# A change to a kernel

A Trainium2 kernel in raw Bass for eight cores. Each change is traced through the code before it is run; then its result is given, and at the end why.

## The inputs

From the reference program:

~~~python
kernel_name = 'mk_adaln_d1_jaxref_r8_c58ec4'
~~~

The reference program's inputs, by name, type and shape, before any split over the cores:

~~~text
L0_attn_x: float32 [8, 512, 128]
L0_attn_wq: float32 [1024, 128]
L0_attn_wk: float32 [1024, 128]
L0_attn_wv: float32 [1024, 128]
L0_attn_wo: float32 [128, 1024]
L0_ffn_g_shared: float32 [128]
L0_ffn_W1_s: float32 [2, 128, 512]
L0_ffn_b1_s: float32 [2, 512]
L0_ffn_W2_s: float32 [2, 512, 128]
L0_ffn_b2_s: float32 [2, 128]
L0_ffn_g_routed: float32 [128]
L0_ffn_W1_r: float32 [8, 128, 512]
L0_ffn_b1_r: float32 [8, 512]
L0_ffn_W2_r: float32 [8, 512, 128]
L0_ffn_b2_r: float32 [8, 128]
L0_ffn_centroids: float32 [128, 8]
L0_c: float32 [8, 128]
L0_wmod: float32 [128, 768]
~~~

## The kernel

This version passes the check below. Parts that the changes do not touch are left out, as marked.

~~~python
from contextlib import ExitStack
import concourse.bass as bass
from concourse import mybir
F32 = mybir.dt.float32
F32R = mybir.dt.float32r
ACT = mybir.ActivationFunctionType
ALU = mybir.AluOpType
AX = mybir.AxisListType
CORES = 8
P = 128
SEQ, C = 512, 128
CHUNKS, DH = 16, 64
PAIRS = CHUNKS // 2
GT = SEQ // CHUNKS
NPOS = GT * CHUNKS
GROUPS = SEQ // GT
QUADS, GQ = SEQ // P, P // GT
IT = NPOS // P
KQ = GQ * IT
TILES = QUADS * KQ
E_S, E_R, HID = 2, 8, 512
E = E_S + E_R
HT = HID // P
TOPK = 2
EPS_LN = 1e-5
EPS_RMS = float(2.0 ** -23)
EULER = 2.718281828459045
RING_S, RING_T, RING_P = 3, 2, 6
RING_H, RING_G, RING_Y, RING_W = 2, 4, 5, 2
EARLY = 7
T_LAG = 5
QK_AT, V_AT, Y_AT = ((1, 3, 8, 11), (0, 3, 8, 11), (0, 3, 8, 11)), ((6, 14), (6, 14), (6, 14)), (12, 14, 15, 15)
QK_OUT, QK_LO, V_OUT = 0, 1, 0
PV_AT = (13, 13, 13, 13, 17, 17, 17, 17)
O_AT = 18
TAIL, LAST_TAIL = 32, 77
LAST_PV, LAST_O, LAST_Y = (69, 73), 74, 77
LAST = 97
HALF_SEQ = SEQ // 2
E_HALVED = 6
HALF_TWO = (0, HALF_SEQ)
UNITS = ([(e, h, t, HALF_SEQ) for t in HALF_TWO for e in range(E_HALVED) for h in range(HT)]
         + [(e, h, 0, SEQ) for e in range(E_HALVED, E - 1) for h in range(HT)]
         + [(E - 1, h, t, HALF_SEQ) for t in HALF_TWO for h in range(HT)])
NU, NA = len(UNITS), E_HALVED * HT
MOD_AT, MOD_STEP, WARM, KEEP_WARM = 2, 2, 6, 1
SPLIT_PLAN = ((9, 33), (34, 38), (39, 43), (44, 45), (46, 48), (49, 51), (52, 53), (54, 56), (68, 73), (82, 83), (84, 88))
SPLIT_SLOTS = [k for first, last in SPLIT_PLAN for k in range(first, last)]
COPY_BEHIND = (1, 2, 5)
FIRST_V_AT, X_AT, Z_AT = (2, 5), 2, 10
GAINS_AT, CENT_AT = (9, 11, 13, 15, 18, 20, 23, 25), 17
A_AT = (66, 67, 69, 72, 74, 76, 76, 77, 77, 77, 78, 78, 78, 79, 79, 79, 82, 82, 82, 82, 85, 85, 87, 88, 89, 90, 91,
        91, 94, 94, 94, 95, 96)
ROUTE_STEP = 13
W2_LAG, END = 4, 9
GATES_AT = 31
SUMS = 1 + E_R
SUM_AT = (34, 48, 51, 52, 53, 56, 63, 64, 69, 71)
FRONT_AT, BACK_AT = (68, 69), 72
ACC_AT = (51, 53, 56, 58, 59)
def end_of(n):
    e = min(n + 1, E - 1)
    return max(u for u in range(NU) if UNITS[u][0] == e and (n != SUMS - 1 or UNITS[u][2] == 0))
def sum_of(e):
    return max(0, e - E_S + 1)
def chain(eng, sem):
    seen = [0]
    def link(ins):
        seen[0] += 1
        ins.then_inc(sem, 1)
        eng.wait_ge(sem, seen[0])
    return link
def program(nc, dram):
    with ExitStack() as ctx:
        sem = lambda name: ctx.enter_context(nc.semaphore(name))
        sb = lambda name, shape, dt=F32: ctx.enter_context(nc.sbuf_tensor("t_" + name, shape, dt))
        psum = lambda name: ctx.enter_context(nc.psum_tensor(name, [P, 512], F32))
        ident, lower = sb("ident", [P, P]), sb("lower", [P, E_R, E_R])
        x, hT, hTq = sb("x", [P, QUADS, C]), sb("hT", [P, QUADS, P]), sb("hTq", [P, QUADS, P])
        mod = sb("mod", [P, 4, C])
        modT = sb("modT", [P, 3])
        unH, unL = sb("unH", [P, SEQ], F32R), sb("unL", [P, SEQ], F32R)
        wq, wk, wv, wo = (sb(name, [P, CHUNKS * DH]) for name in ("wq", "wk", "wv", "wo"))
        raw = sb("raw", [P, RING_W, 2, HID])
        b1, b2T, cent, g2 = sb("b1", [P, E * HT]), sb("b2T", [P, E]), sb("cent", [P, E_R]), sb("g2", [P, 2])
# ... lines 86 to 88 left out
        cT, ec = sb("cT", [P, 1]), sb("ec", [P, 1])
        wmod = raw[:].rearrange("p r k n -> p (r k n)")[:, 0:6 * C]
        stats, mv, rstd = sb("stats", [P, 6]), sb("mv", [P, QUADS, 2]), sb("rstd", [P, QUADS])
        sign, signT = sb("sign", [P, 2, C]), sb("signT", [P, 1])
        Q, KH, KL = (sb(name, [P, 2, GQ, NPOS], F32R) for name in ("Q", "KH", "KL"))
        V = sb("V", [P, 2, GQ, IT, DH])
        prob = sb("prob", [P, RING_P, NPOS])
        PT = sb("PT", [P, GQ, IT, NPOS])
        O = sb("O", [P, PAIRS, P])
        nmax, den, rden = (sb(name, [P, RING_P]) for name in ("nmax", "den", "rden"))
        xq, uq, unq, gu = (sb(name, [P, C]) for name in ("xq", "uq", "unq", "gu"))
        sq, scB = unq, gu
        mv2, rstd2, ms, rr, inv = sb("mv2", [P, 2]), sb("rstd2", [P, 1]), sb("ms", [P, 1]), sb("rr", [P, 1]), sb("inv", [P, 1])
        euler, minus_half = sb("euler", [P, E_R]), sb("minus_half", [P, 1])
        neg_logit, score = sb("neg_logit", [P, QUADS, E_R]), sb("score", [P, QUADS, E_R])
        total, rank, gate = sb("total", [P, 1]), sb("rank", [P, E_R]), sb("gate", [P, QUADS, E_R])
        higher, same = sb("higher", [P, E_R, E_R]), sb("same", [P, E_R, E_R])
        gT = sb("gT", [P, SEQ])
        gates = nc.dram_tensor("gates", (E_R, SEQ), F32, kind="Internal").ap()
        GH, GL = KH[:, 1], KL[:, 1]
        acc = PT[:, 3, 3, :]
        def part(n):
            return PT[:, n // IT, n % IT, :]
        w_late = (Q[:, 0], KH[:, 0], KL[:, 0])
        W_PARTS = ("w1H", "w1L", "w2H", "w2L")
        def weights(name, e):
            return w_early[name][:, e, :] if e < EARLY else w_late[e - EARLY][:, W_PARTS.index(name), :]
        bank_s = [psum("bank_s%d" % i) for i in range(RING_S)]
        bank_t = [psum("bank_t%d" % i) for i in range(RING_T)]
        bank_o, bank_qkv, bank_yu = psum("bank_o"), psum("bank_qkv"), psum("bank_yu")
        VW = IT * DH
        ps_y, ps_u = bank_yu[:, 0:C], bank_yu[:, C:2 * C]
        first_k, first_q = (bank_s[0], bank_s[1], bank_s[2], bank_qkv), (bank_yu, bank_o)
        first_v = (bank_t[1][:, 0:VW], bank_t[1][:, VW:2 * VW], bank_o[:, 0:VW], bank_o[:, VW:2 * VW])
        ps_mod, ps_modT, ps_z = bank_yu, bank_t[1][:, 0:2 * P], (bank_t[0], bank_t[0], bank_o, bank_o)
        bank_h, bank_y = (bank_s[0], bank_s[1]), (bank_t[0], bank_t[1], bank_o, bank_s[2], bank_qkv)
        bank_x, bank_back = bank_yu, (bank_yu, bank_t[0])
        c_loaded, small_loaded = sem("c_loaded"), sem("small_loaded")
        wmod_loaded = [sem("wmod_loaded%d" % i) for i in range(2)]
        x_loaded = [sem("x_loaded%d" % q) for q in range(QUADS)]
        wk_loaded = [sem("wk_loaded%d" % i) for i in range(2)]
        wq_loaded, hq_ready, wv_loaded, wo_loaded = sem("wq_loaded"), sem("hq_ready"), sem("wv_loaded"), sem("wo_loaded")
        expert_loaded = [sem("expert_loaded%d" % i) for i in range(RING_W)]
        const_ready, zero_ready, exp_c, silu_ready, modT_done, modT_ready, mod_done, mod_out, wo_ready = map(sem, (
            "const_ready", "zero_ready", "exp_c", "silu_ready", "modT_done", "modT_ready", "mod_done", "mod_out", "wo_ready"))
        mv_ready, rstd_ready, z_ready, zT_done, h_ready = map(sem, (
            "mv_ready", "rstd_ready", "z_ready", "zT_done", "h_ready"))
        first_k_done, qk_done, part_hi, part_lo, k_copied, v_done, first_v_ready, v_ready = map(sem, (
            "first_k_done", "qk_done", "part_hi", "part_lo", "k_copied", "v_done", "first_v_ready", "v_ready"))
        s_done, max_done, exp_done, rden_done, p_scaled, t_done, t_out, pv_done, o_dve, o_act, y_done = map(sem, (
            "s_done", "max_done", "exp_done", "rden_done", "p_scaled", "t_done", "t_out", "pv_done", "o_dve", "o_act",
            "y_done"))
        x_new, mv2_ready, rstd2_ready, u_ready, ms_ready, rr_ready, un_ready, x_out = map(sem, (
            "x_new", "mv2_ready", "rstd2_ready", "u_ready", "ms_ready", "rr_ready", "un_ready", "x_out"))
        unT_done, un_hi, un_lo, logit_done, logit_out, score_exp, cent_ready = map(sem, (
            "unT_done", "un_hi", "un_lo", "logit_done", "logit_out", "score_exp", "cent_ready"))
        w_split, h_done, g_ready, g_hi, g_lo, w2_done, y_gated, acc_done = map(sem, (
            "w_split", "h_done", "g_ready", "g_hi", "g_lo", "w2_done", "y_gated", "acc_done"))
        gate_ready, gT_done, gT_out, gate_out, back_done, res_ready, stored = map(sem, (
            "gate_ready", "gT_done", "gT_out", "gate_out", "back_done", "res_ready", "stored"))
        gates_stored, gate_loaded = sem("gates_stored"), [sem("gate_loaded%d" % i) for i in range(2)]
        dve_chain, pool_chain = sem("dve_chain"), sem("pool_chain")
        HALF = (slice(0, DH), slice(DH, P))
        def wait(eng, s, count):
            if count > 0:
                eng.wait_ge(s, count)
        def by_group(rows, bank):
            return bank[rows, :].rearrange("p (c g t) -> p c g t", c=4, g=GQ)
        def into_groups(buf, rows, par, half, odd):
            v = buf[rows, par, :, :].rearrange("p g (c o t) -> p o c g t", o=2, t=GT)
            return v[:, odd, 4 * half:4 * half + 4]
        def o_half(m, p, odd):
            slot = (2 * p + m) % GQ
            return (O[HALF[odd], :, slot * GT:(slot + 1) * GT],
                    bank_o[HALF[m], :].rearrange("p (c o t) -> p o c t", o=2, t=GT)[:, odd])
        def qk_bank(quad, f):
            return first_q[f - 2] if quad == 0 else bank_qkv
        def v_bank(quad, slot):
            return first_v[slot] if quad == 0 else bank_qkv[:, slot % 2 * VW:(slot % 2 + 1) * VW]
        def tail_quad(k, offset):
            if k == LAST_TAIL + offset:
                return QUADS - 1
            q, r = divmod(k - TAIL - offset, KQ)
            return q if r == 0 and 0 <= q < QUADS - 1 else None
        def out_pair(k):
            if k == LAST_O:
                return GROUPS // 2 - 1
            p, r = divmod(k - O_AT, 8)
            return p if r == 0 and 0 <= p < GROUPS // 2 - 1 else None
        def units_at(k):
            return [u for u, at in enumerate(A_AT) if at == k]
        def y_bank(s, t0):
            return bank_y[(s + (s == SUMS - 1 and t0 > 0)) % RING_Y]
        def g_buffer(u):
            return prob[:, (TILES + u % RING_G) % RING_P, 0:UNITS[u][3]]
        LATE_UNITS = range(len(A_AT), NU + END)
        def pe_qk(pe, quad, f):
            w, half = (wk, wq)[f // 2], f % 2
            if quad == 0:
                pe.wait_ge(wq_loaded, 16)
            else:
                if quad > 1 or f > 1:
                    pe.wait_ge(v_ready, GQ * (quad - 1) + f - f % 2)
                if f % 2:
                    pe.wait_ge(part_lo, 2 * (4 * quad + f))
            pe.wait_ge(*((h_ready, quad + 1) if f < 2 else (hq_ready, quad + 1)))
            for c in range(4):
                pair = 4 * half + c
                mm = pe.matmul(qk_bank(quad, f)[:, c * P:(c + 1) * P], w[:, pair * P:(pair + 1) * P], (hT, hTq)[f // 2][:, quad, :],
                               start=True, stop=True)
            mm.then_inc(qk_done, 1)
        def pe_first_k(pe, n):
            half, odd = divmod(n, 2)
            if odd == 0:
                pe.wait_ge(wk_loaded[half], 16)
            pe.wait_ge(h_ready, 1)
            for c in range(4):
                chunk = 2 * (4 * half + c) + odd
                for m in range(2):
                    mm = pe.matmul(first_k[n][HALF[m], c * P:(c + 1) * P], wk[:, chunk * DH:(chunk + 1) * DH],
                                   hT[:, 0, :], start=True, stop=True, tile_position=(0, m * DH))
            mm.then_inc(first_k_done, 1)
        def pe_v(pe, quad, slot):
            if quad == 0 and slot == 0:
                pe.wait_ge(wv_loaded, 16)
            if quad == 0 and slot == 2:
                pe.wait_ge(part_lo, 8)
            if quad and slot % 2 == 0:
                pe.wait_ge(part_lo, 2 * (4 * quad + slot) + 4)
            rows = wv[:].rearrange("p (a c d) -> p c a d", c=4, d=DH)
            for c in range(4):
                mm = pe.matmul(v_bank(quad, slot)[c * GT:(c + 1) * GT, :], hT[:, quad, slot * GT:(slot + 1) * GT],
                               rows[:, c], start=True, stop=True, tile_position=(0, c * GT))
            mm.then_inc(v_done, 1)
        def pe_score(pe, k):
            if k < TILES:
                quad, kq = divmod(k, KQ)
                par, slot, i = quad % 2, kq // IT, k % IT
                if k == 0:
                    pe.wait_ge(part_lo, 6)
                if k == 2:
                    pe.wait_ge(part_lo, 8)
                if quad and kq == 0:
                    pe.wait_ge(part_lo, 8 * (quad + 1))
                    pe.wait_ge(k_copied, 64 * quad)
                wait(pe, exp_done, k - RING_S + 1)
                for part in (KH, KL):
                    mm = pe.matmul(bank_s[k % RING_S][:], Q[:, par, slot, i * P:(i + 1) * P], part[:, par, slot, :],
                                   start=(part is KH), stop=(part is KL))
                mm.then_inc(s_done, 1)
        def pe_turn(pe, k):
            kt = k - T_LAG
            if 0 <= kt < TILES:
# ... lines 242 to 247 left out
                for a in range(IT):
                    mm = pe.transpose(bank_t[kt % RING_T][:, a * P:(a + 1) * P],
                                      prob[:, kt % RING_P, a * P:(a + 1) * P], ident[:])
                mm.then_inc(t_done, 1)
        def pe_values(pe, k):
            quad, kq = divmod(k, KQ)
            if quad + 1 < QUADS and kq in V_AT[quad]:
                for slot in range(2):
                    pe_v(pe, quad + 1, 2 * V_AT[quad].index(kq) + slot)
        def pe_products(pe, k):
            for j, at in enumerate(PV_AT):
                p, r = divmod(k - at, 8)
                if r == 0 and 0 <= p < GROUPS // 2 - 1:
                    pe_pv(pe, p, j)
                if k == LAST_PV[j // IT]:
                    pe_pv(pe, GROUPS // 2 - 1, j)
        def pe_project(pe, k):
            quad, kq = divmod(k, KQ)
            if quad + 1 < QUADS and kq in QK_AT[quad]:
                pe_qk(pe, quad + 1, QK_AT[quad].index(kq))
        def pe_out(pe, k):
# ... lines 269 to 301 left out
        def pe_slot(pe, k):
            pe_values(pe, k)
            pe_score(pe, k)
            pe_turn(pe, k)
            pe_out(pe, k)
            pe_project(pe, k)
            pe_products(pe, k)
            pe_tail(pe, k)
            for u in units_at(k):
                pe_unit(pe, u)
        def pe_pv(pe, p, j):
            half, a = divmod(j, IT)
            cols = slice(half * NPOS // 2, (half + 1) * NPOS // 2)
            if a == 0:
                pe.wait_ge(t_out, 8 * p + IT + 2 * (half + 1))
            if j == 0:
                pe.wait_ge(*((v_ready, 2 * p + 2 - GQ) if p > 1 else (first_v_ready, GQ)))
                pe.wait_ge(h_ready, QUADS)
                wait(pe, o_dve, 2 * p)
                wait(pe, o_act, 2 * p)
# ... lines 322 to 327 left out
        def pe_unit(pe, u):
            if u < NU:
# ... lines 330 to 335 left out
                if u == NA:
                    pe.wait_ge(un_lo, QUADS)
                wait(pe, g_ready, u - RING_H + 1)
                for n_pass, (w, un) in enumerate((("w1H", unH), ("w1H", unL), ("w1L", unH))):
# ... lines 340 to 342 left out
                if u == GATES_AT:
                    pe.wait_ge(gate_ready, QUADS)
                    for q in range(QUADS):
                        mm = pe.transpose(bank_x[0:E_R, q * P:(q + 1) * P], gate[:, q, :], ident[:])
# ... lines 347 to 370 left out
        BACK_ROWS = (acc, part(SUMS - 3), part(SUMS - 2), part(SUMS - 1))
        def back_at(q):
            return bank_back[q // 2][:, q % 2 * P:(q % 2 + 1) * P]
        def pe_back(pe, half, rows):
            for n in rows:
                if n == 0:
# ... lines 377 to 382 left out
                if n == 3:
                    pe.wait_ge(y_gated, SUMS + half)
                for q in range(2 * half, 2 * half + 2):
                    mm = pe.matmul(back_at(q), BACK_ROWS[n][:, q * P:(q + 1) * P], ident[:],
                                   start=(n == 0 and q % 2 == 0), stop=(n == 3), is_transpose=True, skip_group_check=True)
                if n == 3:
                    mm.then_inc(back_done, 1)
        def act_qk(act, quad, f):
            for odd in range(2):
                act.wait_ge(qk_done, 4 * quad + f - 1)
                act.activation(into_groups((KH, Q)[f // 2], HALF[0], quad % 2, f % 2, odd),
                               by_group(HALF[odd], qk_bank(quad, f)), ACT.Copy).then_inc(part_hi, 1)
        def act_score(act, k):
            if k < TILES:
                act.wait_ge(max_done, k + 1)
                wait(act, t_done, k - RING_P + 1)
                r = k % RING_P
                act.activation(prob[:, r, :], bank_s[k % RING_S][:], ACT.Exp, bias=nmax[:, r:r + 1],
                               accum_out=den[:, r:r + 1]).then_inc(exp_done, 1)
        def act_project(act, k):
            quad, kq = divmod(k - QK_OUT, KQ)
            if 0 <= quad and quad + 1 < QUADS and kq in QK_AT[quad]:
                act_qk(act, quad + 1, QK_AT[quad].index(kq))
        def act_turn(act, k):
            kt = k - T_LAG
            if 0 <= kt < TILES:
                g, i = divmod(kt, IT)
                act.wait_ge(t_done, kt + 1)
                if i == 0:
                    wait(act, pv_done, g // 2 - 1)
                act.activation(PT[:, g % GQ, :, i * P:(i + 1) * P],
                               bank_t[kt % RING_T][:].rearrange("p (a q) -> p a q", a=IT), ACT.Copy).then_inc(t_out, 1)
        def act_out(act, k):
            p = out_pair(k)
            if p is not None:
                act.wait_ge(pv_done, p + 1)
                wait(act, y_done, p // 2)
                for odd in range(2):
                    o, sums = o_half(1, p, odd)
                    act.activation(o, sums, ACT.Copy).then_inc(o_act, 1)
        def act_first_k(act, n):
            act.wait_ge(first_k_done, n + 1)
            act.activation(into_groups(KH, slice(0, P), 0, *divmod(n, 2)), by_group(slice(0, P), first_k[n]), ACT.Copy
                           ).then_inc(part_hi, 1)
        def act_first_v(act, slot):
            act.wait_ge(v_done, slot - slot % 2 + 2)
            act.activation(V[:, 0, slot, :, :], v_bank(0, slot).rearrange("p (a d) -> p a d", d=DH), ACT.Copy
                           ).then_inc(first_v_ready, 1)
        def act_slot(act, k):
            act_out(act, k)
            act_turn(act, k)
            act_project(act, k)
            act_score(act, k)
            quad = tail_quad(k, 3)
            if quad is not None:
                act.wait_ge(u_ready, quad + 1)
                act.activation(sq[:], uq[:], ACT.Square, accum_out=ms[:]).then_inc(ms_ready, 1)
            quad = tail_quad(k, 7)
            if quad is not None:
                act.wait_ge(unT_done, quad + 1)
                act.activation(unH[:, quad * P:(quad + 1) * P], ps_u, ACT.Copy).then_inc(un_hi, 1)
            if k == TILES + 1:
                act.preload_act_table_set("gelu_and_others")
            for u in units_at(k):
                act_unit(act, u)
        def act_unit(act, u):
            if u < NU:
                n, (e, h) = UNITS[u][3], UNITS[u][:2]
                if u < RING_G:
                    act.wait_ge(t_done, TILES - RING_P + u + 1)
                act.wait_ge(h_done, u + 1)
                wait(act, g_lo, u - RING_G + 1)
                b = e * HT + h
                act.activation(g_buffer(u), bank_h[u % RING_H][:, 0:n], ACT.Gelu, bias=b1[:, b:b + 1]
                               ).then_inc(g_ready, 1)
            v = u - 1
            if 0 <= v < NU:
                n = UNITS[v][3]
                if v == 0:
                    act.wait_ge(s_done, TILES)
                wait(act, w2_done, v - RING_G + 1)
                act.wait_ge(g_ready, v + 1)
                act.activation(GH[:, v % RING_G, 0:n], g_buffer(v), ACT.Copy).then_inc(g_hi, 1)
            if u == GATES_AT + 1:
                act.wait_ge(gT_done, 1)
                act.activation(gT[0:E_R, :], bank_x[0:E_R, :], ACT.Copy).then_inc(gT_out, 1)
        def dve_qk(dve, quad, f, odd):
            dve.wait_ge(part_hi, 2 * (4 * quad + f) + odd + 1)
            hi, lo = ((KH, KL), (Q, Q))[f // 2]
            dve.tensor_tensor(into_groups(lo, HALF[f // 2], quad % 2, f % 2, odd), by_group(HALF[odd], qk_bank(quad, f)),
                              into_groups(hi, HALF[0], quad % 2, f % 2, odd), ALU.subtract).then_inc(part_lo, 1)
        def dve_first_k(dve, n):
            dve.wait_ge(part_hi, n + 1)
            dve.tensor_tensor(into_groups(KL, slice(0, P), 0, *divmod(n, 2)), by_group(slice(0, P), first_k[n]),
                              into_groups(KH, slice(0, P), 0, *divmod(n, 2)), ALU.subtract).then_inc(part_lo, 1)
        def dve_v(dve, quad, slot):
            dve.wait_ge(v_done, GQ * quad + slot - slot % 2 + 2)
            wait(dve, pv_done, 2 * (quad - 2) + slot // 2 + 1)
            dve.tensor_copy(V[:, quad % 2, slot, :, :], v_bank(quad, slot).rearrange("p (a d) -> p a d", d=DH)
                            ).then_inc(v_ready, 1)
        def dve_slot(dve, link, k):
            p = out_pair(k)
            if p is not None:
                dve.wait_ge(pv_done, p + 1)
                wait(dve, y_done, p // 2)
                for odd in range(2):
                    o, sums = o_half(0, p, odd)
                    dve.tensor_copy(o, sums).then_inc(o_dve, 1)
            if k < TILES:
                r = k % RING_P
                dve.wait_ge(s_done, k + 1)
                dve.tensor_reduce(nmax[:, r:r + 1], bank_s[k % RING_S][:], AX.X, ALU.max, negate=True
                                  ).then_inc(max_done, 1)
            quad, kq = divmod(k - V_OUT, KQ)
            if 0 <= quad and quad + 1 < QUADS and kq in V_AT[quad]:
                for slot in range(2):
                    dve_v(dve, quad + 1, 2 * V_AT[quad].index(kq) + slot)
            quad, kq = divmod(k - QK_LO, KQ)
            if 0 <= quad and quad + 1 < QUADS and kq in QK_AT[quad]:
                for odd in range(2):
                    dve_qk(dve, quad + 1, QK_AT[quad].index(kq), odd)
            if 1 <= k <= TILES:
                r = (k - 1) % RING_P
# ... lines 506 to 510 left out
        def dve_mod(dve, link, step):
            g, gc = mod[:, 0:4:3, :], modT[:, 2:3]
            if step == 0:
                dve.wait_ge(mod_out, 2)
                dve.tensor_scalar(sign[:], g, 0.0, 2.0, ALU.is_ge, ALU.mult)
                link(dve.tensor_scalar(signT[:], gc, 0.0, 2.0, ALU.is_ge, ALU.mult))
# ... lines 517 to 525 left out
            if step == 5:
                link(dve.tensor_scalar(mod[:, 2, :], mod[:, 2, :], 1.0, None, ALU.add))
            if step in (6, 7):
                if step == 6:
                    dve.wait_ge(wo_loaded, 16)
                w = wo[:].rearrange("p (a c) -> p a c", c=C)[:, (step - 6) * PAIRS // 2:(step - 5) * PAIRS // 2]
                dve.tensor_tensor(w, w, mod[:, 0, :].unsqueeze(1).to_broadcast([P, PAIRS // 2, C]), ALU.mult
                                  ).then_inc(wo_ready, 1)
        def dve_tail(dve, link, k):
# ... lines 535 to 543 left out
            if quad is not None:
                dve.wait_ge(rstd2_ready, quad + 1)
                link(dve.tensor_scalar(uq[:], xq[:], mv2[:, 0:1], rstd2[:], ALU.subtract, ALU.mult))
                link(dve.tensor_tensor(uq[:], uq[:], mod[:, 2, :], ALU.mult))
                dve.tensor_tensor(uq[:], uq[:], mod[:, 1, :], ALU.add).then_inc(u_ready, 1)
            quad = tail_quad(k, 5)
            if quad is not None:
# ... lines 551 to 554 left out
            if quad is not None:
                cols = slice(quad * P, (quad + 1) * P)
                dve.wait_ge(un_hi, quad + 1)
                dve.tensor_tensor(unL[:, cols], ps_u, unH[:, cols], ALU.subtract).then_inc(un_lo, 1)
            quad = tail_quad(k, 10)
            if quad is not None:
# ... lines 561 to 588 left out
        def dve_unit(dve, u):
# ... lines 590 to 600 left out
            if u in SUM_AT:
# ... lines 602 to 613 left out
                ins.then_inc(y_gated, 1)
        def dve_back(dve, half):
            quads = slice(2 * half, 2 * half + 2)
            dve.wait_ge(back_done, half + 1)
            dve.tensor_tensor(x[:, quads, :], bank_back[half][:, 0:HALF_SEQ].rearrange("p (q c) -> p q c", c=C),
                              x[:, quads, :], ALU.add).then_inc(res_ready, 1)
        def split_step(pool, i):
            e, step = divmod(i, 5)
            w1, w2 = raw[:, e % RING_W, 0, :], raw[:, e % RING_W, 1, :]
            if e == EARLY and step == 0:
                pool.wait_ge(s_done, (QUADS - 1) * KQ)
            if step == 0:
                pool.wait_ge(expert_loaded[e % RING_W], 32 * (e // RING_W + 1))
# ... lines 627 to 630 left out
            if step == 2:
                pool.tensor_tensor(weights("w1L", e), w1, weights("w1H", e), ALU.subtract).then_inc(w_split, 1)
            if step == 3:
                split_link(pool.tensor_scalar(weights("w2H", e), w2, 1.0, 0.0, ALU.mult, ALU.add))
            if step == 4:
                pool.tensor_tensor(weights("w2L", e), w2, weights("w2H", e), ALU.subtract).then_inc(w_split, 1)
        pool_links = []
        def split_link(ins):
            pool_links[0](ins)
        def pool_slot(pool, k):
# ... lines 641 to 652 left out
            if quad is not None:
                pool.wait_ge(ms_ready, quad + 1)
                pool_links[0](pool.tensor_scalar(rr[:], ms[:], C * EPS_RMS, 1.0, ALU.add, ALU.mult))
                pool.tensor_tensor(rr[:], rr[:], minus_half[:], ALU.pow).then_inc(rr_ready, 1)
                pool_links[0](pool.tensor_tensor(gu[:], uq[:], mod[:, 3, :], ALU.mult))
                pool.tensor_tensor(x[:, quad, :], xq[:], gu[:], ALU.add).then_inc(x_out, 1)
            quad = tail_quad(k, 11)
# ... lines 660 to 664 left out
        def load_expert(eng, e):
            w1, w2, i = ("w1s", "w2s", e) if e < E_S else ("w1r", "w2r", e - E_S)
            done = expert_loaded[e % RING_W]
            eng.dma_start(raw[:, e % RING_W, 0, :], dram[w1][i]).then_inc(done, 16)
            eng.dma_start(raw[:, e % RING_W, 1, :].rearrange("p (h c) -> p h c", h=HT),
                          dram[w2][i].rearrange("(h p) c -> p h c", p=P)).then_inc(done, 16)
        def copy_keys(sp, quad):
            for half in range(2):
                for buf, ready in ((KH, part_hi), (KL, part_lo)):
                    sp.wait_ge(ready, 2 * (4 * quad + half) + 2)
                    cols = slice(8 * half * GT, 8 * (half + 1) * GT)
                    sp.dma_start(buf[HALF[1], quad % 2, :, cols].bitcast(F32),
                                 buf[HALF[0], quad % 2, :, cols].bitcast(F32)).then_inc(k_copied, 16)
        block = ctx.enter_context(nc.Block())
        @block.sync
        def _(sp):
            xr = dram["x"].rearrange("(q p) c -> p q c", p=P)
            sp.dma_start(x[:, 0, :], xr[:, 0, :]).then_inc(x_loaded[0], 16)
            sp.dma_start(wmod[:, 0:2 * C], dram["wmod"][:, 0:2 * C]).then_inc(wmod_loaded[0], 16)
            for i in range(2):
                cols = slice(i * 4 * P, (i + 1) * 4 * P)
                sp.dma_start(wk[:, cols], dram["wkT"][:, cols]).then_inc(wk_loaded[i], 16)
            sp.dma_start(wq[:], dram["wqT"]).then_inc(wq_loaded, 16)
            for q in range(1, QUADS):
                sp.dma_start(x[:, q, :], xr[:, q, :]).then_inc(x_loaded[q], 16)
            sp.dma_start(wv[:], dram["wvT"]).then_inc(wv_loaded, 16)
            sp.dma_start(wmod[:, 2 * C:], dram["wmod"][:, 2 * C:]).then_inc(wmod_loaded[1], 16)
            for name, t in (("cent", cent), ("g2", g2), ("b1", b1), ("b2T", b2T)):
                sp.dma_start(t[:], dram[name]).then_inc(small_loaded, 16)
            sp.dma_start(wo[:], dram["woT"]).then_inc(wo_loaded, 16)
            sp.wait_ge(mod_done, 2)
            for e in range(E):
                if e >= RING_W:
                    sp.wait_ge(w_split, 2 * (e - RING_W + 1))
                load_expert(sp, e)
                if e in COPY_BEHIND:
                    copy_keys(sp, COPY_BEHIND.index(e) + 1)
            sp.wait_ge(gT_out, 1)
            sp.dma_start(gates, gT[0:E_R, :]).then_inc(gates_stored, 16)
            sp.wait_ge(gates_stored, 16)
            for s in range(1, SUMS):
                sp.dma_start(part(s), gates[s - 1, :].partition_broadcast(P)).then_inc(gate_loaded[(s - 1) // 4], 16)
            out = dram["out"].rearrange("(q p) c -> p q c", p=P)
            for i in range(2):
                half = slice(i * QUADS // 2, (i + 1) * QUADS // 2)
                sp.wait_ge(res_ready, i + 1)
                sp.dma_start(out[:, half, :], x[:, half, :]).then_inc(stored, 16)
            sp.wait_ge(stored, 32)
        @block.tensor
        def _(pe):
            pe.wait_ge(zero_ready, 1)
            for i in range(WARM):
                pe.matmul(bank_s[0][:, 0:P], uq[:], uq[:], start=True, stop=True)
            pe.wait_ge(silu_ready, 1)
            pe.wait_ge(wmod_loaded[0], 16)
            for k in range(2):
                mm = pe.matmul(ps_modT[:, k * P:(k + 1) * P], wmod[:, k * C:(k + 1) * C], scB[:], start=True, stop=True)
            mm.then_inc(modT_done, 1)
            pe.wait_ge(const_ready, 1)
            pe.wait_ge(z_ready, 1)
            pe.transpose(ps_z[0][:, 0:P], hT[:, 0, :], ident[:]).then_inc(zT_done, 1)
            for i in range(KEEP_WARM):
                pe.matmul(bank_s[0][:, 0:P], uq[:], uq[:], start=True, stop=True)
            for n in range(4):
                pe_first_k(pe, n)
            for f in range(2, 4):
                pe_qk(pe, 0, f)
            pe.wait_ge(z_ready, 2)
            pe.transpose(ps_z[1][:, P:2 * P], hT[:, 1, :], ident[:]).then_inc(zT_done, 1)
            for k in range(LAST):
                pe_slot(pe, k)
                if k == Z_AT:
                    pe.wait_ge(z_ready, QUADS)
                    pe.wait_ge(first_v_ready, GQ)
                    for q in range(2, QUADS):
                        mm = pe.transpose(ps_z[q][:, q * P:(q + 1) * P], hT[:, q, :], ident[:])
                    mm.then_inc(zT_done, 1)
                if k in FIRST_V_AT:
                    for slot in range(2):
                        pe_v(pe, 0, 2 * FIRST_V_AT.index(k) + slot)
                if k == MOD_AT:
                    pe.wait_ge(wmod_loaded[1], 16)
                    pe.matmul(ps_mod[:], scB[:], wmod[:, 2 * C:6 * C], start=True, stop=True).then_inc(mod_done, 1)
                if k == MOD_AT + MOD_STEP:
                    pe.wait_ge(mod_out, 1)
                    pe.matmul(ps_mod[:, 0:1], wmod[:, 5 * C:6 * C], scB[:, 0:1], start=True, stop=True).then_inc(mod_done, 1)
            for u in LATE_UNITS:
                for half in range(2):
                    if u == FRONT_AT[half]:
                        pe.wait_ge(gT_out, 1)
                        pe_back(pe, half, (0, 1))
                if u == BACK_AT:
                    pe_back(pe, 0, (2, 3))
                pe_unit(pe, u)
            pe_back(pe, 1, (2, 3))
        @block.scalar
        def _(act):
            act.preload_act_table_set("exp_and_others")
            act.dma_start(cT[:], dram["cT"]).then_inc(c_loaded, 16)
            act.wait_ge(c_loaded, 16)
            act.activation(ec[:], cT[:], ACT.Exp, scale=-1.0).then_inc(exp_c, 1)
            act.wait_ge(modT_ready, 1)
            def modulated(q):
                act.wait_ge(zT_done, min(q, 2) + 1)
                act.activation(hT[:, q, :], ps_z[q][:, q * P:(q + 1) * P], ACT.Identity, scale=modT[:, 1:2],
                               bias=modT[:, 0:1]).then_inc(h_ready, 1)
            modulated(0)
            for n in range(4):
                act_first_k(act, n)
            for f in range(2, 4):
                act_qk(act, 0, f)
            modulated(1)
            for k in range(LAST):
                act_slot(act, k)
                if k in FIRST_V_AT:
                    for slot in range(2):
                        act_first_v(act, 2 * FIRST_V_AT.index(k) + slot)
                if k == Z_AT:
                    for q in range(2, QUADS):
                        modulated(q)
                if k == MOD_AT:
                    act.wait_ge(mod_done, 1)
                    act.activation(mod[:].rearrange("p k c -> p (k c)"), ps_mod[:], ACT.Copy).then_inc(mod_out, 1)
                if k == MOD_AT + MOD_STEP:
                    act.wait_ge(mod_done, 2)
                    act.activation(modT[:, 2:3], ps_mod[:, 0:1], ACT.Copy).then_inc(mod_out, 1)
            for u in LATE_UNITS:
                act_unit(act, u)
        @block.vector
        def _(dve):
            link = chain(dve, dve_chain)
            def statistics(q):
                dve.wait_ge(x_loaded[q], 16)
                wait(dve, mv_ready, q)
                link(dve.bn_stats(stats[:], x[:, q, :]))
                dve.bn_aggr(mv[:, q, :], stats[:]).then_inc(mv_ready, 1)
            dve.memset(uq[:], 0.0).then_inc(zero_ready, 1)
            statistics(0)
            dve.wait_ge(exp_c, 1)
            link(dve.tensor_scalar(ec[:], ec[:], 1.0, None, ALU.add))
            link(dve.reciprocal(ec[:], ec[:]))
            dve.tensor_tensor(scB[:], ec[:].to_broadcast([P, P]), cT[:].to_broadcast([P, P]), ALU.mult
                              ).then_inc(silu_ready, 1)
            dve.wait_ge(rstd_ready, 1)
            dve.tensor_scalar(hT[:, 0, :], x[:, 0, :], mv[:, 0, 0:1], rstd[:, 0:1], ALU.subtract, ALU.mult
                              ).then_inc(z_ready, 1)
            dve.wait_ge(modT_done, 1)
            dve.tensor_copy(modT[:, 0:1], ps_modT[:, 0:1])
            dve.tensor_scalar(modT[:, 1:2], ps_modT[:, P:P + 1], 1.0, None, ALU.add).then_inc(modT_ready, 1)
            dve_first_k(dve, 0)
            dve_first_k(dve, 1)
# ... lines 816 to 818 left out
            for f in range(2, 4):
                for odd in range(2):
                    dve_qk(dve, 0, f, odd)
            for k in range(LAST):
                dve_slot(dve, link, k)
                if k == X_AT:
                    for q in range(2, QUADS):
                        statistics(q)
                if k in GAINS_AT:
                    dve_mod(dve, link, GAINS_AT.index(k))
                if k == CENT_AT:
                    dve.wait_ge(small_loaded, 64)
                    link(dve.tensor_copy(centH[:], cent[:]))
                    dve.tensor_tensor(centL[:], cent[:], centH[:], ALU.subtract).then_inc(cent_ready, 1)
                    dve.tensor_tensor(b2s[:], b2T[:, 0:1], b2T[:, 1:2], ALU.add)
            for u in LATE_UNITS:
# ... lines 835 to 839 left out
        def _(pool):
# ... lines 841 to 846 left out
            def scaled(q):
                pool.wait_ge(h_ready, q + 1)
                pool.tensor_scalar(hTq[:, q, :], hT[:, q, :], float(DH) ** -0.5, 1.0, ALU.mult, ALU.mult
                                   ).then_inc(hq_ready, 1)
            def deviation(q):
                pool.wait_ge(mv_ready, q + 1)
                link(pool.tensor_scalar(rstd[:, q:q + 1], mv[:, q, 1:2], EPS_LN, 1.0, ALU.add, ALU.mult))
                return pool.tensor_tensor(rstd[:, q:q + 1], rstd[:, q:q + 1], minus_half[:], ALU.pow)
            def normalized(q):
                link(deviation(q))
                pool.tensor_scalar(hT[:, q, :], x[:, q, :], mv[:, q, 0:1], rstd[:, q:q + 1], ALU.subtract, ALU.mult
                                   ).then_inc(z_ready, 1)
# ... lines 859 to 874 left out
            for s in range(1, SUMS):
                if s % 4 == 1:
                    pool.wait_ge(gate_loaded[s // 4], 64)
                pool.tensor_scalar(part(s), part(s), modT[:, 2:3], 1.0, ALU.mult, ALU.mult).then_inc(gate_out, 1)
def kernel(L0_attn_x, L0_attn_wq, L0_attn_wk, L0_attn_wv, L0_attn_wo, L0_ffn_g_shared, L0_ffn_W1_s, L0_ffn_b1_s,
           L0_ffn_W2_s, L0_ffn_b2_s, L0_ffn_g_routed, L0_ffn_W1_r, L0_ffn_b1_r, L0_ffn_W2_r, L0_ffn_b2_r,
# ... lines 881 to 899 left out
    dram = {k[:-5]: nc.dram_tensor(k, v.shape, F32, kind="ExternalInput").ap() for k, v in maps[0].items()}
    dram["out"] = nc.dram_tensor("out_dram", (SEQ, C), F32, kind="ExternalOutput").ap()
# ... lines 902 to 905 left out
~~~

## The check

Each version is built for the chip and then run in the instruction-level simulator with its race detector on. The run must end, and the outputs must be finite and agree with the reference within bounds. A version can fail by a data race, a semaphore race, a deadlock, NaN or inf, wrong values, a read of memory that it has not written, or a refusal by the build. The simulator fills memory that was never written with NaN and refuses most reads of bytes that still belong to an earlier tile.

## Change 1, to the kernel above

~~~diff
--- before.py
+++ after.py
@@ -43,7 +43,7 @@
          + [(e, h, 0, SEQ) for e in range(E_HALVED, E - 1) for h in range(HT)]
          + [(E - 1, h, t, HALF_SEQ) for t in HALF_TWO for h in range(HT)])
 NU, NA = len(UNITS), E_HALVED * HT
-MOD_AT, MOD_STEP, WARM, KEEP_WARM = 2, 2, 6, 1
+WARM, KEEP_WARM = 8, 2
 SPLIT_PLAN = ((9, 33), (34, 38), (39, 43), (44, 45), (46, 48), (49, 51), (52, 53), (54, 56), (68, 73), (82, 83), (84, 88))
 SPLIT_SLOTS = [k for first, last in SPLIT_PLAN for k in range(first, last)]
 COPY_BEHIND = (1, 2, 5)
@@ -120,13 +120,13 @@
         ps_y, ps_u = bank_yu[:, 0:C], bank_yu[:, C:2 * C]
         first_k, first_q = (bank_s[0], bank_s[1], bank_s[2], bank_qkv), (bank_yu, bank_o)
         first_v = (bank_t[1][:, 0:VW], bank_t[1][:, VW:2 * VW], bank_o[:, 0:VW], bank_o[:, VW:2 * VW])
-        ps_mod, ps_modT, ps_z = bank_yu, bank_t[1][:, 0:2 * P], (bank_t[0], bank_t[0], bank_o, bank_o)
+        ps_mod, ps_gate, ps_modT, ps_z = bank_t[1], bank_t[0][:, 2 * P:2 * P + 1], bank_t[1][:, 0:2 * P], (bank_t[0], bank_t[0], bank_o, bank_o)
         bank_h, bank_y = (bank_s[0], bank_s[1]), (bank_t[0], bank_t[1], bank_o, bank_s[2], bank_qkv)
         bank_x, bank_back = bank_yu, (bank_yu, bank_t[0])
         c_loaded, small_loaded = sem("c_loaded"), sem("small_loaded")
         wmod_loaded = [sem("wmod_loaded%d" % i) for i in range(2)]
         x_loaded = [sem("x_loaded%d" % q) for q in range(QUADS)]
-        wk_loaded = [sem("wk_loaded%d" % i) for i in range(2)]
+        wk_loaded = [sem("wk_loaded%d" % i) for i in range(4)]
         wq_loaded, hq_ready, wv_loaded, wo_loaded = sem("wq_loaded"), sem("hq_ready"), sem("wv_loaded"), sem("wo_loaded")
         expert_loaded = [sem("expert_loaded%d" % i) for i in range(RING_W)]
         const_ready, zero_ready, exp_c, silu_ready, modT_done, modT_ready, mod_done, mod_out, wo_ready = map(sem, (
@@ -157,6 +157,8 @@
         def into_groups(buf, rows, par, half, odd):
             v = buf[rows, par, :, :].rearrange("p g (c o t) -> p o c g t", o=2, t=GT)
             return v[:, odd, 4 * half:4 * half + 4]
+        def first_key(buf, n):
+            return buf[:, 0, :, :].rearrange("p g (c t) -> p c g t", t=GT)[:, 4 * n:4 * n + 4]
         def o_half(m, p, odd):
             slot = (2 * p + m) % GQ
             return (O[HALF[odd], :, slot * GT:(slot + 1) * GT],
@@ -198,12 +200,10 @@
                                start=True, stop=True)
             mm.then_inc(qk_done, 1)
         def pe_first_k(pe, n):
-            half, odd = divmod(n, 2)
-            if odd == 0:
-                pe.wait_ge(wk_loaded[half], 16)
+            pe.wait_ge(wk_loaded[n], 16)
             pe.wait_ge(h_ready, 1)
             for c in range(4):
-                chunk = 2 * (4 * half + c) + odd
+                chunk = 4 * n + c
                 for m in range(2):
                     mm = pe.matmul(first_k[n][HALF[m], c * P:(c + 1) * P], wk[:, chunk * DH:(chunk + 1) * DH],
                                    hT[:, 0, :], start=True, stop=True, tile_position=(0, m * DH))
@@ -211,6 +211,7 @@
         def pe_v(pe, quad, slot):
             if quad == 0 and slot == 0:
                 pe.wait_ge(wv_loaded, 16)
+                pe.wait_ge(mod_out, 1)
             if quad == 0 and slot == 2:
                 pe.wait_ge(part_lo, 8)
             if quad and slot % 2 == 0:
@@ -422,7 +423,7 @@
                     act.activation(o, sums, ACT.Copy).then_inc(o_act, 1)
         def act_first_k(act, n):
             act.wait_ge(first_k_done, n + 1)
-            act.activation(into_groups(KH, slice(0, P), 0, *divmod(n, 2)), by_group(slice(0, P), first_k[n]), ACT.Copy
+            act.activation(first_key(KH, n), by_group(slice(0, P), first_k[n]), ACT.Copy
                            ).then_inc(part_hi, 1)
         def act_first_v(act, slot):
             act.wait_ge(v_done, slot - slot % 2 + 2)
@@ -473,8 +474,8 @@
                               into_groups(hi, HALF[0], quad % 2, f % 2, odd), ALU.subtract).then_inc(part_lo, 1)
         def dve_first_k(dve, n):
             dve.wait_ge(part_hi, n + 1)
-            dve.tensor_tensor(into_groups(KL, slice(0, P), 0, *divmod(n, 2)), by_group(slice(0, P), first_k[n]),
-                              into_groups(KH, slice(0, P), 0, *divmod(n, 2)), ALU.subtract).then_inc(part_lo, 1)
+            dve.tensor_tensor(first_key(KL, n), by_group(slice(0, P), first_k[n]),
+                              first_key(KH, n), ALU.subtract).then_inc(part_lo, 1)
         def dve_v(dve, quad, slot):
             dve.wait_ge(v_done, GQ * quad + slot - slot % 2 + 2)
             wait(dve, pv_done, 2 * (quad - 2) + slot // 2 + 1)
@@ -681,14 +682,15 @@
             xr = dram["x"].rearrange("(q p) c -> p q c", p=P)
             sp.dma_start(x[:, 0, :], xr[:, 0, :]).then_inc(x_loaded[0], 16)
             sp.dma_start(wmod[:, 0:2 * C], dram["wmod"][:, 0:2 * C]).then_inc(wmod_loaded[0], 16)
-            for i in range(2):
-                cols = slice(i * 4 * P, (i + 1) * 4 * P)
+            for i in range(4):
+                cols = slice(i * 2 * P, (i + 1) * 2 * P)
                 sp.dma_start(wk[:, cols], dram["wkT"][:, cols]).then_inc(wk_loaded[i], 16)
             sp.dma_start(wq[:], dram["wqT"]).then_inc(wq_loaded, 16)
-            for q in range(1, QUADS):
+            sp.dma_start(x[:, 1, :], xr[:, 1, :]).then_inc(x_loaded[1], 16)
+            sp.dma_start(wmod[:, 2 * C:], dram["wmod"][:, 2 * C:]).then_inc(wmod_loaded[1], 16)
+            sp.dma_start(wv[:], dram["wvT"]).then_inc(wv_loaded, 16)
+            for q in range(2, QUADS):
                 sp.dma_start(x[:, q, :], xr[:, q, :]).then_inc(x_loaded[q], 16)
-            sp.dma_start(wv[:], dram["wvT"]).then_inc(wv_loaded, 16)
-            sp.dma_start(wmod[:, 2 * C:], dram["wmod"][:, 2 * C:]).then_inc(wmod_loaded[1], 16)
             for name, t in (("cent", cent), ("g2", g2), ("b1", b1), ("b2T", b2T)):
                 sp.dma_start(t[:], dram[name]).then_inc(small_loaded, 16)
             sp.dma_start(wo[:], dram["woT"]).then_inc(wo_loaded, 16)
@@ -729,6 +731,10 @@
                 pe_first_k(pe, n)
             for f in range(2, 4):
                 pe_qk(pe, 0, f)
+            pe.wait_ge(wmod_loaded[1], 16)
+            pe.wait_ge(modT_ready, 1)
+            pe.matmul(ps_mod[:], scB[:], wmod[:, 2 * C:6 * C], start=True, stop=True).then_inc(mod_done, 1)
+            pe.matmul(ps_gate, wmod[:, 5 * C:6 * C], scB[:, 0:1], start=True, stop=True).then_inc(mod_done, 1)
             pe.wait_ge(z_ready, 2)
             pe.transpose(ps_z[1][:, P:2 * P], hT[:, 1, :], ident[:]).then_inc(zT_done, 1)
             for k in range(LAST):
@@ -742,12 +748,6 @@
                 if k in FIRST_V_AT:
                     for slot in range(2):
                         pe_v(pe, 0, 2 * FIRST_V_AT.index(k) + slot)
-                if k == MOD_AT:
-                    pe.wait_ge(wmod_loaded[1], 16)
-                    pe.matmul(ps_mod[:], scB[:], wmod[:, 2 * C:6 * C], start=True, stop=True).then_inc(mod_done, 1)
-                if k == MOD_AT + MOD_STEP:
-                    pe.wait_ge(mod_out, 1)
-                    pe.matmul(ps_mod[:, 0:1], wmod[:, 5 * C:6 * C], scB[:, 0:1], start=True, stop=True).then_inc(mod_done, 1)
             for u in LATE_UNITS:
                 for half in range(2):
                     if u == FRONT_AT[half]:
@@ -773,6 +773,10 @@
                 act_first_k(act, n)
             for f in range(2, 4):
                 act_qk(act, 0, f)
+            act.wait_ge(mod_done, 1)
+            act.activation(mod[:].rearrange("p k c -> p (k c)"), ps_mod[:], ACT.Copy).then_inc(mod_out, 1)
+            act.wait_ge(mod_done, 2)
+            act.activation(modT[:, 2:3], ps_gate, ACT.Copy).then_inc(mod_out, 1)
             modulated(1)
             for k in range(LAST):
                 act_slot(act, k)
@@ -782,12 +786,6 @@
                 if k == Z_AT:
                     for q in range(2, QUADS):
                         modulated(q)
-                if k == MOD_AT:
-                    act.wait_ge(mod_done, 1)
-                    act.activation(mod[:].rearrange("p k c -> p (k c)"), ps_mod[:], ACT.Copy).then_inc(mod_out, 1)
-                if k == MOD_AT + MOD_STEP:
-                    act.wait_ge(mod_done, 2)
-                    act.activation(modT[:, 2:3], ps_mod[:, 0:1], ACT.Copy).then_inc(mod_out, 1)
             for u in LATE_UNITS:
                 act_unit(act, u)
         @block.vector
~~~

### Trace

1. The diff, hunk by hunk.
- Constants: `MOD_AT` and `MOD_STEP` go; WARM 6 to 8, KEEP_WARM 1 to 2 (dummy matmuls into `bank_s[0]`).
- Banks: `ps_mod` moves from `bank_yu` to `bank_t[1]`; new `ps_gate` is column 256 of `bank_t[0]`.
- `wk_loaded` grows from 2 to 4 semaphores.
- New `first_key`; `pe_first_k`, `act_first_k`, `dve_first_k` take chunks 4n..4n+3.
- `pe_v` slot 0 of quad 0 gains a wait on `mod_out` 1.
- SP: wk in four pieces; order becomes wq, x1, wmod tail, wv, x2, x3.
- PE: the mod matmul and the gate matmul move before the quad 1 transpose.
- ACT: both copies move before `modulated(1)`; their blocks in the k loops go.

2. Removed names. `MOD_AT` and `MOD_STEP` are read, in the printed lines, only by the blocks that are removed in the PE and ACT loops. No printed use survives. The left-out functions are not likely users but cannot be read.

3. wk pieces. Piece i covers columns 256i to 256i+255. `pe_first_k(n)` reads `wk[:, chunk * DH:(chunk + 1) * DH]` with chunk = 4n + c. For n=0 that is columns 0..255, for n=2 columns 512..767, for n=3 columns 768..1023. Each lies in piece n, and `pe.wait_ge(wk_loaded[n], 16)` covers it. `pe_qk` for K starts at quad 1, after all four waits on the same queue.

4. Key layout. `by_group` reads bank columns as c*128 + g*32 + t. `first_key(KH, n)` gives [P, 4, 4, 32], and position (4n+c)*32+t in group g. The former form put chunk 2(4*half+c)+odd at the same kind of position, so key chunk j still lands at 32j. Over n = 0..3 chunks 0..15 are written once each. The shapes agree, dim 0 is the partition dim, and DVE takes one PSUM input and one SBUF input. The layout is right.

5. Counts. `part_hi` and `part_lo` still get one increment per first K piece. `pe_score` at k=0 waits `part_lo` 6, at k=2 `part_lo` 8. Four K pieces plus two for f=2 make 6; f=3 adds two for 8. Q positions 0..255 are chunks 0..7, which is half 0, and k=2 reads chunks 8..11 after 8. The lines between `dve_first_k(dve, 1)` and the `dve_qk` loop are left out but unchanged, so the counts there stand. `copy_keys` handles only quads 1 to 3 with unchanged thresholds.

6. `ps_mod` in `bank_t[1]`. Earlier content: `ps_modT`, columns 0..255, read by two DVE instructions, the second of which increments `modT_ready`. Could the 512-column matmul overwrite the first read? PE issues `pe.wait_ge(modT_ready, 1)` first. VectorE runs its queue strict FIFO, the first read precedes the second there, and the same pair of writes to `modT` is covered by the same increment for ACT. Output is 512 fp32, exactly one bank. Operands are `scB`, written before `silu_ready`, and `wmod[:, 2*C:6*C]`, awaited through `wmod_loaded[1]`.

7. Next writer of `bank_t[1]`: `pe_v(0, 0)` at k=2. It now waits `mod_out` 1, which the copy out of `ps_mod` raises. `mod_out` has one incrementing engine, in order, 1 then 2. `pe_turn` reaches `bank_t[1]` at kt=1, k=6, later on the same PE queue than that wait. This bank closes.

8. `bank_yu` lost its mod use. Its first use is `first_q[0]` by `pe_qk(0, 2)`; the former waits before MOD_AT came from `pe_score` k=2 and that line remains. Later users are partly left out, but the `part_lo` 8 wait precedes the tail at k=32.

9. Deadlock question: ACT waits `mod_done` 1 before `modulated(1)`. PE reaches the matmul after `pe_first_k` and `pe_qk(0, 2..3)`, which need wk, wq, `h_ready` 1 and `hq_ready` 1. ACT supplies `h_ready` 1 from `modulated(0)`; the wmod tail DMA waits on nothing. PE's `modT_ready` comes from DVE before its K work. SP waits `mod_done` 2 only before experts, which overwrite `raw` under `wmod`; both matmuls have then finished. No cycle.

10. Scalar memory. `scB` is `gu`; Pool writes `gu` only in the tail. `uq` stays zero through the extra warm matmuls, and DVE first rewrites it in the tail. KEEP_WARM writes `bank_s[0]` before `first_k[0]` on the same engine. `mod` readers start at k=9 with `mod_out` 2. `modT[:, 2:3]` is written by ACT only and is disjoint from columns 0 and 1.

11. `ps_gate` in `bank_t[0]`, before its write. `ps_z[0]` is columns 0..127 of the same bank, read by `modulated(0)`. PE has passed `pe.wait_ge(h_ready, 1)` in `pe_first_k`, so that read is finished before the gate matmul. One column by K=128 is legal, and both flags of `start=True` clear bits only; no group is open there. That side closes.

12. `ps_gate` after its write. PE issues:
`pe.matmul(ps_gate, ...).then_inc(mod_done, 1)`, then `pe.wait_ge(z_ready, 2)`, then `pe.transpose(ps_z[1][:, P:2 * P], ...)`.
`ps_z[1]` is also `bank_t[0]`, columns 128..255, all 128 partitions. ACT issues `act.wait_ge(mod_done, 2)` and reads `ps_gate`, column 256, all 128 partitions. Bytes are disjoint, but bank and quadrants are the same. What orders the transpose against the ACT read? ACT's wait for `zT_done` 2 comes only afterwards, in `modulated(1)`. PE's only wait between them is `z_ready` 2.

13. Could `z_ready` 2 imply `mod_out` 2 through a left-out line? In the version before the change, `mod_out` 1 needed `mod_done` 1, issued at k=2, behind `pe.wait_ge(z_ready, 2)` on PE. Had `z_ready` 2 depended on `mod_out`, that version would have hung. The hidden Pool and DVE lines are unchanged, so no such dependency exists. The transpose and the read are unordered in both directions.

14. Weight of this. The Trainium skill's PSUM page says a TensorE write and a ScalarE read on one bank × quadrant collide even at disjoint columns, and that guarding must go by bank. The surrounding code keeps to this: `act_first_v` waits for both slots of a bank, `min(q, 2) + 1` waits for both transposes in `bank_o`, and `act_qk`/`dve_qk` split one bank by `HALF` rows.

15. Timing. ACT first copies 512 columns of `ps_mod`, roughly half a microsecond, then reads one column. If `z_ready` is already 2, the transpose may be over by then; if Pool is late, it can coincide. A detector working from ordering reports it on any schedule; one working from byte overlap or simulated time might not.

16. Afterwards `bank_t[0]` is written at k=5 by `pe_turn`. `pe_qk(1, 0)` at k=1 waits `h_ready` 2, which ACT raises after the gate read, so this later use is ordered.

17. Weighing. Values, counts, loads and `bank_t[1]` all close. The one open place is the PE transpose into `bank_t[0]` beside ACT's read of `ps_gate`, with no edge between them. The forecast is a PSUM bank conflict reported as a data race, with real doubt over whether the detector works by bank or by bytes.

Verdict before the run: it fails with a data race (chance of passing: 42 in 100).

### Result

The version failed with a data race.

~~~text
PsumBankConflict: PSUM bank conflict (core 0): Activation READ(bank_t0) and the earlier PE WRITE(bank_t0) both use PSUM bank 3, partitions 0-31, and nothing orders them: the earlier instruction is PE instruction #56 and engine Activation is only synchronized with PE instructions through #55.
Prior Instruction I-215 :  PE Matmult wait:S[z_ready]>=2 out=[dt.float32@bank_t0_set+128:[[512, 128], [1, 128]]] in=[dt.float32@t_ident_set:[[128, 128], [1, 128]], dt.float32@t_hT_set+128:[[512, 128], [1, 128]]] start_tensor_calc=True stop_tensor_calc=True is_transpose=True tile_size=(128, 128) tile_position=(0, 0)  update:S[zT_done]++1
Current Instruction I-1847 : ACT Activation wait:S[mod_done]>=2 out=[dt.float32@t_modT_set+2:[[3, 128], [1, 1]]] in=[dt.float32@bank_t0_set+256:[[512, 128], [1, 1]], 0, 1, 0] func=ActivationFunctionType.Copy  update:S[mod_out]++1
~~~

## Trying a fix

Step 12 found this fault: the PE write of `bank_t0` at +128, instruction #56, is the `ps_z[1]` transpose; the Activation read at +256 is `ps_gate`, ordered only through #55. PE must wait for `mod_out` 2 before transposing; this keeps the early gate matmul and its bank.

~~~diff
--- before.py
+++ after.py
@@ -737,4 +737,5 @@
             pe.matmul(ps_gate, wmod[:, 5 * C:6 * C], scB[:, 0:1], start=True, stop=True).then_inc(mod_done, 1)
             pe.wait_ge(z_ready, 2)
+            pe.wait_ge(mod_out, 2)
             pe.transpose(ps_z[1][:, P:2 * P], hT[:, 1, :], ident[:]).then_inc(zT_done, 1)
             for k in range(LAST):
~~~

The second `mod_out` increment belongs to the `ps_gate` copy, so the transpose follows that read. ACT reaches both copies before it waits for `zT_done` 2 in `modulated(1)`, and both matmuls precede the new wait, so no cycle forms. Later writes to `bank_t[0]` follow on the same PE queue. The counts stay as they were. The remaining risk is a second conflict, hidden by this one, that rests on left-out lines around the earlier modulation work. Chance of passing: 88 in 100.

The patched version passed the check.

The run confirms that holding the transpose until `mod_out` 2 closes the conflict and brings no deadlock or second fault in the check; the patched version was not run on a chip. The patch cures the fault. It gives up any overlap of that transpose with ACT's two modulation copies, and keeps the early matmuls. Another bank for `ps_gate` would need waits of its own.

## Why change 1 failed

The deciding rule is in the Trainium skill's PSUM page: two engines on one bank × quadrant must be ordered, even at disjoint columns. Before the change the gate result lay in `bank_yu`, away from this transpose. That page measures TensorE writes against ScalarE reads as `PSUM_COLLISION`, with wrong data for most colliding reads. A chip is therefore exposed whenever the two overlap in time (not run).

The trace in hindsight. The forecast was right. Step 12 decided it, and step 13 excluded a hidden edge soundly, from the earlier passing version's own order on PE.

Recounted, these hold: `part_lo` 6 and 8, wk columns 0 to 1023 in four pieces, and k=5 and k=6 for the first two turns.

Step 14 is too strict where it says that guarding must go by bank: the page's rule is bank × quadrant, and the split by `HALF` rows that the step cites relies on the quadrants. Here both accesses cover all 128 partitions, so the forecast stands.

The result settles step 15's doubt: the checker works by bank and quadrant and by ordering, since it reported disjoint columns and gives as its ground that nothing orders them. Step 8 rested partly on left-out users of `bank_yu`, and step 2 on unseen functions. Step 10's claim that only ACT writes `modT[:, 2:3]` also goes beyond the print: `dve_mod` names that column `gc`, and part of it is left out. The patched version passed with those lines unchanged, so the check found no fault there. The trace named no second fault, and none showed.

To carry over. When a small PSUM result moves into a bank that other matmuls or transposes write, check that each reader on another engine is ordered against every PE write to that bank and quadrant, including writes to other columns issued after the semaphore it waits for.
